# Query preparation and query projection of the sparse attention pipeline moved one tile earlier on TensorE and ScalarE

A Trainium2 kernel in raw Bass, reviewed for correctness before it was run.

## The reference

~~~python
import numpy as np
import jax
import jax.numpy as jnp
def _softmax(x, axis=-1):
    return jax.nn.softmax(x, axis=axis)
def _gelu(x):
    return jax.nn.gelu(x, approximate=True)
def _silu(x):
    return jax.nn.silu(x)
def _sigmoid(x):
    return jax.nn.sigmoid(x)
def _layernorm(x, axis=-1, eps=1e-05):
    m = jnp.mean(x, axis=axis, keepdims=True)
    v = jnp.var(x, axis=axis, keepdims=True)
    return (x - m) / jnp.sqrt(v + eps)
def _scatter_add(tgt, idx, src, axis=0):
    return tgt.at[idx].add(src)
def _segment_sum(src, seg, n):
    return jax.ops.segment_sum(src, seg, n)
kernel_name = 'mk_adj_resnorm_d1_adj_r2_83be5f'
def setup_inputs(seed: int=0):
    np.random.seed(seed)
    _w = jnp.asarray
    def _rec_inputs():
        import jax
        import jax.numpy as jnp
        _gk = jax.random.key(seed)
        x = -0.0005207 + 1.001 * jax.random.normal(jax.random.fold_in(_gk, 1), (4096, 256), jnp.float32)
        _a = jax.random.bernoulli(jax.random.fold_in(_gk, 2), 0.000488281, (4096, 4096))
        _af = _a.astype(jnp.float32)
        adj = _af
        return (x, adj)
    x, adj = _rec_inputs()
    def _L0_gnn_setup():
        import jax, jax.numpy as jnp
        import numpy as np
        N = 2048
        INPUT_DIM = 256
        KEY_DIM = 64
        OUT_DIM = 256
        N_HEADS = 8
        def _xavier_normal(key, shape, gain):
            fan_in, fan_out = (shape[-2], shape[-1])
            std = gain * (2.0 / (fan_in + fan_out)) ** 0.5
            return jax.random.normal(key, shape, dtype=jnp.float32) * std
        key = jax.random.key(seed)
        kx, ka, kk, kq, kv, ko = jax.random.split(key, 6)
        gain = 2.0 ** 0.5
        node_matrix = jax.random.normal(kx, (N, INPUT_DIM), dtype=jnp.float32)
        adjacency_matrix = jax.random.randint(ka, (N, N), 0, 2).astype(jnp.float32)
        Wks = _xavier_normal(kk, (N_HEADS, INPUT_DIM, KEY_DIM), gain)
        Wqs = _xavier_normal(kq, (N_HEADS, INPUT_DIM, KEY_DIM), gain)
        Wvs = _xavier_normal(kv, (N_HEADS, INPUT_DIM, KEY_DIM), gain)
        Wo = _xavier_normal(ko, (N_HEADS, KEY_DIM, OUT_DIM), gain)
        return {'node_matrix': node_matrix, 'adjacency_matrix': adjacency_matrix, 'Wks': Wks, 'Wqs': Wqs, 'Wvs': Wvs, 'Wo': Wo}
    _L0_gnn_all = _L0_gnn_setup()
    _L0_gnn_in = {k: v for k, v in _L0_gnn_all.items() if k in ('Wks', 'Wqs', 'Wvs', 'Wo')}
    del _L0_gnn_all
    return {'x': x, 'adj': adj, 'L0_gnn_Wks': _L0_gnn_in['Wks'], 'L0_gnn_Wqs': _L0_gnn_in['Wqs'], 'L0_gnn_Wvs': _L0_gnn_in['Wvs'], 'L0_gnn_Wo': _L0_gnn_in['Wo']}
def reference(x, adj, L0_gnn_Wks, L0_gnn_Wqs, L0_gnn_Wvs, L0_gnn_Wo):
    import jax
    import jax.numpy as jnp
    def _L0_gnn_ref(node_matrix, adjacency_matrix, Wks, Wqs, Wvs, Wo):
        import jax, jax.numpy as jnp
        import numpy as np
        N = 2048
        INPUT_DIM = 256
        KEY_DIM = 64
        OUT_DIM = 256
        N_HEADS = 8
        def _xavier_normal(key, shape, gain):
            fan_in, fan_out = (shape[-2], shape[-1])
            std = gain * (2.0 / (fan_in + fan_out)) ** 0.5
            return jax.random.normal(key, shape, dtype=jnp.float32) * std
        n = adjacency_matrix.shape[0]
        adj = jnp.maximum(adjacency_matrix, jnp.eye(n, dtype=adjacency_matrix.dtype))
        keys = jnp.einsum('nj,hjk->hnk', node_matrix, Wks)
        queries = jnp.einsum('nj,hjk->hnk', node_matrix, Wqs)
        values = jnp.einsum('nj,hjk->hnk', node_matrix, Wvs)
        key_dim = Wks.shape[-1]
        atts = jnp.einsum('hqk,hmk->hqm', queries, keys) / key_dim ** 0.5
        atts = atts - 1e+16 * (1.0 - adj)[None, :, :]
        atts = jax.nn.softmax(atts, axis=-1)
        return jnp.einsum('hqm,hmk,hko->qo', atts, values, Wo)
    x = _layernorm(x + _L0_gnn_ref(x, adj, L0_gnn_Wks, L0_gnn_Wqs, L0_gnn_Wvs, L0_gnn_Wo), axis=-1)
    return x
_drawn_inputs = setup_inputs
def setup_inputs(seed=0):
    import zlib
    import numpy as np
    out = dict(_drawn_inputs(seed))
    spreads = {}
    factors = {}
    for name, (base, spread) in spreads.items():
        noise = np.random.default_rng([zlib.crc32(name.encode()), seed]).standard_normal(out[name].shape)
        drawn = base * np.exp(spread * noise) if base else spread * noise
        out[name] = jnp.asarray(drawn.astype(out[name].dtype))
    for name, factor in factors.items():
        out[name] = (out[name] * factor).astype(out[name].dtype)
    return out
~~~

## The kernel before

This version passed the check below.

Parts that the change does not touch are left out, as marked.

~~~python
import numpy as np
import concourse.bass as bass
from concourse import mybir
from contextlib import ExitStack
def graph_attention_resnorm_kernel(nc, x, adj, wks, wqs, wvs, wo, out):
    fp32 = mybir.dt.float32
    bf16 = mybir.dt.bfloat16
    i32 = mybir.dt.int32
    u32 = mybir.dt.uint32
    ALU = mybir.AluOpType
    ACT = mybir.ActivationFunctionType
    AX = mybir.AxisListType
    P = 128
    N, D = x.shape
    H, _, KD = wks.shape
    HK = H * KD
    T = N // P
    DC = D // P
    HC = HK // P
    EPS = 1e-5
    BIG = 1e16
    SCALE = float(KD) ** -0.5
    BANK = 512
    NB = N // BANK
    DIGITS = N // BANK
    KEY = BANK
    SEGS = 4
    SEG = BANK // SEGS
    LEVELS = 3
    BIAS = 127 * KEY
    NEAR = 16
    CAND = LEVELS * SEGS * 8
    GT = 16
    G = T // GT
    CAPS = [12, 5, 5, 4, 4, 4, 3, 3, 3, 3, 2, 2, 2, 2, 2, 1]
    LIMITS = [(0, 1, 12), (1, 3, 5), (3, 6, 4), (6, 10, 3), (10, 15, 2), (15, 16, 1)]
    ORDER = [15, 14, 13, 12, 11, 10, 9, 8, 0, 7, 6, 5, 4, 3, 2, 1] + [GT + i for i in (1, 2, 3, 4, 5, 6, 7, 0, 8, 9, 10, 11, 12, 13, 14, 15)]
    CAP = [CAPS[i % GT] for i in ORDER]
    SLOTS = 25
# ... lines 40 to 47 left out
    ROOM = rooms()
    PIECE = 6
    TURNS, TILES, SCANS, BATCH = 4, 8, 6, 3
    EARLY = TURNS * SCANS
    BATCHES = [(a, min(BATCH, T - a)) for a in range(0, T, BATCH)]
    STEPS = 4 + 4 * LEVELS + 1 + 3 * BATCH + 3
    NBAD = 2 * len(BATCHES) + G * len(LIMITS)
    RING = 8
    SIDES = 4
    RESULTS = 6
    LAG = 7
    SORT_AT = 8
    ORDER_AT = 12
    LISTS_AT = 13
    HALF = N // 2
    kv = nc.dram_tensor("kv_table", (N, 2 * HK), fp32, kind="Internal").ap()
    order = nc.dram_tensor("order_table", (N, 1 + NEAR), i32, kind="Internal").ap()
    ctx = ExitStack()
    with ctx:
        def sb(name, shape, dt=fp32):
            return ctx.enter_context(nc.sbuf_tensor(name, shape, dt))
        def sem(name):
            return ctx.enter_context(nc.semaphore(name))
# ... lines 71 to 152 left out
        banks = [ctx.enter_context(nc.psum_tensor(f"bank{i}", [P, BANK], fp32)) for i in range(8)]
        PACK, XT, KV = 0, 2, 4
        XQ_PS, OT_PS, Q_PS, O_PS, Y_PS = 2, 3, 4, 6, 7
# ... lines 156 to 279 left out
        def _(sp):
# ... lines 281 to 296 left out
            def turn(i, first=False, last=False):
                for e in range(TILES):
                    n = i * TILES + e
                    if not (last and e == TILES - 1):
                        if not (first and e < 3):
                            sp.wait_ge(rows_out[(e + 1) % 4], i * 32 + ((e + 1) // 4) * 16)
                        sp.dma_start(row[:, (e + 1) % 4, 2 * HK:], x_v[n + 1, :, :]).then_inc(x_in[(e + 1) % 4], 16)
                    j = scanned(e)
                    if j is not None:
                        load_adj(i * SCANS + j + 1, (j + 1) % 2, first=(first and j == 0))
                    if not (first and e < 2):
                        store(n - 2, (e - 2) % 4)
            def read_order(g):
# ... lines 310 to 327 left out
                with sp.Fori(0, H) as h:
                    sp.wait_ge(g_head_done, h * T + 1)
                    sp.dma_start(vh[:], kv_h[:, :, H + h, :]).then_inc(g_head_in, 16)
                    sp.dma_start(woh[:], wo[h, :, :]).then_inc(g_head_in, 16)
                    sp.dma_start(wqh[:], wqs[h, :, :].rearrange("(c p) k -> p c k", p=P)).then_inc(g_head_in, 16)
                    with sp.Fori(0, NB) as b:
                        sp.wait_ge(g_kT_ps, h * NB + b + 1)
                        sp.dma_start(k_nat[:], kv_b[b, :, :, h, :]).then_inc(g_k_in, 16)
                    with sp.Fori(0, T) as t:
                        sp.wait_ge(g_qT_ps, h * T + t + 1)
                        sp.dma_start(x_nat[:], x_v[t, :, :]).then_inc(g_q_in, 16)
                        sp.wait_ge(g_pT_ps, (h * T + t) * NB + 1)
                        sp.dma_start(logits[:], adj_t[t, :, :]).then_inc(g_adj_in, 16)
                with sp.Fori(0, T) as t:
                    sp.wait_ge(g_ln, t + 1)
                    sp.dma_start(out_t[t, :, :], res[:, t, :]).then_inc(g_out, 16)
                sp.wait_ge(g_out, 16 * T)
        @block.gpsimd
        def _(pool):
            nc.gpsimd.memset(ident[:], 0.0).then_inc(ident_zero, 1)
            nc.gpsimd.iota(column[0:1, :], [[256, BANK // 256], [0, 256]], base=0, channel_multiplier=0,
                           allow_small_or_imprecise_dtypes=True).then_inc(column_ok, 1)
            nc.gpsimd.iota(column_lo[:], [[0, BANK // 256], [1, 256]], base=0, channel_multiplier=0,
                           allow_small_or_imprecise_dtypes=True).then_inc(column_ok, 1)
            pool.wait_ge(ident_zero, 1)
            nc.gpsimd.affine_select(out=ident[:], in_=ident[:], compare_op=ALU.not_equal, fill=1.0, base=0,
                                    pattern=[[-1, P]], channel_multiplier=1).then_inc(ident_ok, 1)
            nc.gpsimd.memset(before[:], 0.0).then_inc(before_zero, 1)
            nc.gpsimd.memset(ones[:], 1.0).then_inc(sort_consts, 1)
            nc.gpsimd.iota(degrees[:], [[-1, NEAR], [0, GT]], base=NEAR, channel_multiplier=0,
                           allow_small_or_imprecise_dtypes=True).then_inc(sort_consts, 1)
            nc.gpsimd.iota(nodes[:], [[P, T]], base=0, channel_multiplier=1).then_inc(sort_consts, 1)
            pool.wait_ge(before_zero, 1)
            nc.gpsimd.affine_select(out=before[:], in_=before[:], compare_op=ALU.is_gt, fill=-1.0, base=0,
                                    pattern=[[1, P]], channel_multiplier=-1).then_inc(sort_consts, 1)
            nc.gpsimd.memset(arena[:], 0.0).then_inc(arena_zero, 1)
            pool.wait_ge(arena_zero, 1)
            def write_order(g):
                pool.wait_ge(rank_ok, g + 1)
                for i in range(g * GT, (g + 1) * GT):
                    nc.gpsimd.indirect_dma_start(order[:, :], bass.IndirectOffsetOnAxis(ap=rank[:, i:i + 1], axis=0),
                                                 rec[:, i, :], None).then_inc(order_out, 16)
            write_order(0)
            for b in range(4):
                pool.wait_ge(rows_out[b], 16 * (T // 4))
            def fetch(t):
                place = ORDER[t]
                pool.wait_ge(near_ok, t // GT + 1)
                if t >= RING:
                    pool.wait_ge(joined, t - RING + 1)
                nc.gpsimd.indirect_dma_start(xq[:, t % RING, :], None, x[:, :],
                                             bass.IndirectOffsetOnAxis(ap=near[:, place, 0:1], axis=0)).then_inc(xq_in[t % RING], 16)
                if ROOM[t][1]:
                    pool.wait_ge(pv_ps, ROOM[t][1])
                for a in range(CAP[t]):
                    nc.gpsimd.indirect_dma_start(gathered(t)[:, a, :], None, kv[:, :],
                                                 bass.IndirectOffsetOnAxis(ap=near[:, place, 1 + a:2 + a], axis=0),
                                                 bounds_check=N - 1, oob_is_err=False).then_inc(kv_in[t % RING], 16)
            def give(t):
                pool.wait_ge(normed, t + 1)
                nc.gpsimd.indirect_dma_start(out[:, :], bass.IndirectOffsetOnAxis(ap=near[:, ORDER[t], 0:1], axis=0),
                                             joined_sb[:, t % RESULTS, :], None).then_inc(given[t % RESULTS], 16)
            for t in range(T + LAG):
                if t < T:
                    fetch(t)
                if t == ORDER_AT:
                    write_order(1)
                if t >= LAG:
                    give(t - LAG)
            for b in range(RESULTS):
                pool.wait_ge(given[b], 16 * len(range(b, T, RESULTS)))
            pool.sem_inc(sparse_done, 1)
        @block.tensor
        def _(pe):
            pe.wait_ge(ident_ok, 1)
            pe.wait_ge(digits_ok, 2 + DIGITS)
            pe.wait_ge(w_in, 16 * 2 * DC)
            def pack(t, b, first=False):
                pe.wait_ge(diag_ok, t + 1)
                if not first:
                    pe.wait_ge(keys_ok, t - 1)
                packed_ps = banks[PACK + b][:]
                halves = adj_sb[:, b, :, :].rearrange("p h m -> p (h m)").bitcast(bf16).rearrange("p (m two) -> p m two", two=2)
                for k in range(DIGITS):
                    last = nc.tensor.matmul(packed_ps, digit[:, k, :], halves[:, k * BANK:(k + 1) * BANK, 1],
                                            start=(k == 0), stop=False)
                last.then_inc(adj_used, 1)
                nc.tensor.matmul(packed_ps, ones2[:], column[:], start=False, stop=True).then_inc(packed, 1)
            def project(n, b, x_loads, first=False):
                pe.wait_ge(x_in[b], x_loads * 16)
                for c in range(DC):
                    last = nc.tensor.transpose(banks[XT + b % 2][:, c * P:(c + 1) * P],
                                               row[:, b, 2 * HK + c * P:2 * HK + (c + 1) * P], ident[:])
                last.then_inc(xT_ps, 1)
                pe.wait_ge(xT_ok, n + 1)
                for j in range(2):
                    if not first:
                        pe.wait_ge(kv_copied, n * 2 - 3 + j)
                    for c in range(DC):
                        last = nc.tensor.matmul(banks[KV + 2 * (b % 2) + j][:], xT[:, b % 2, c, :],
                                                w[:, c, j * HK:(j + 1) * HK], start=(c == 0), stop=(c == DC - 1))
                    last.then_inc(kv_ps, 1)
            def places(g):
                flat = onehot[:].rearrange("p d t -> p (d t)")
                pe.wait_ge(onehot_ok, g + 1)
                nc.tensor.matmul(banks[PACK][:, 0:NEAR * GT], ones[:], flat, start=True, stop=True)
                nc.tensor.matmul(banks[PACK][:, NEAR * GT:2 * NEAR * GT], before[:], flat, start=True,
                                 stop=True).then_inc(place_ps, 1)
            def turn(i, first=False, last=False):
                for e in range(TILES):
                    project(i * TILES + e, e % 4, i * (TILES // 4) + e // 4 + 1, first=(first and e < 2))
                    if first and e == 0:
                        pe.wait_ge(column_in, 16)
                    j = scanned(e)
                    if j is not None:
                        if last and j == 4:
                            pe.wait_ge(rank_ok, 1)
                        pack(i * SCANS + j, j % 2, first=(first and j < 2))
                    if last and e == 3:
                        pe.wait_ge(keys_ok, i * SCANS + 3)
                        places(0)
            pe.wait_ge(sort_consts, 4)
            every_turn(pe, turn, lambda: None)
            def turned(t):
                pe.wait_ge(xq_in[t % RING], (t // RING + 1) * 16)
                for c in range(DC):
                    last = nc.tensor.transpose(banks[XQ_PS][:, c * P:(c + 1) * P], xq[:, t % RING, c * P:(c + 1) * P], ident[:])
                last.then_inc(xqT_ps, 1)
            def query(t):
                if t >= 2:
                    pe.wait_ge(shifted, t - 1)
                pe.wait_ge(xqT_ok, t + 1)
                for c in range(DC):
                    last = nc.tensor.matmul(banks[Q_PS + t % 2][:], xT[:, 0, c, :], w[:, c, 2 * HK:],
                                            start=(c == 0), stop=(c == DC - 1))
                last.then_inc(q_ps, 1)
            def accumulate(t):
                pe.wait_ge(weighted, t + 1)
                v = gathered(t)
                for a in range(CAP[t]):
                    last = nc.tensor.matmul(banks[O_PS][:], ident[:], v[:, a, HK:], start=(a == 0), stop=(a == CAP[t] - 1))
                last.then_inc(pv_ps, 1)
            def turn_sum(t):
                pe.wait_ge(o_copied, t + 1)
                for k in range(HC):
                    last = nc.tensor.transpose(banks[OT_PS][:, k * P:(k + 1) * P], o_sb[:, k * P:(k + 1) * P], ident[:])
                last.then_inc(oT_ps, 1)
            def project_sum(t):
                if t:
                    pe.wait_ge(joined, t)
                pe.wait_ge(oT_copied, t + 1)
                for k in range(HC):
                    last = nc.tensor.matmul(banks[Y_PS][:, 0:D], oT_sb[:, k, :], wo_sb[:, k, :],
                                            start=(k == 0), stop=(k == HC - 1))
                last.then_inc(y_ps, 1)
            pe.wait_ge(wq_in, 16 * DC)
            pe.wait_ge(wo_in, 16)
            pe.wait_ge(kv_copied, 2 * T)
            for t in range(2):
                turned(t)
                query(t)
            turned(2)
            for v in range(T + 1):
                if v:
                    accumulate(v - 1)
                if v and v + 1 < T:
                    query(v + 1)
                if EARLY + v < T:
                    pack(EARLY + v, (EARLY + v) % 2)
                if v == SORT_AT:
                    places(1)
                if v:
                    turn_sum(v - 1)
                if v and v + 2 < T:
                    turned(v + 2)
                if v:
                    project_sum(v - 1)
            pe.wait_ge(bad_ok, 1)
            nc.tensor.matmul(banks[PACK][:, 0:NBAD], ones_f[:, 0:P], bad[:], start=True, stop=True).then_inc(bad_ps, 1)
            pe.wait_ge(flag_ok, 1)
            crowded = pe.value_load(flag[0:1, 0:1], min_val=0, max_val=1 << 20)
            pe.wait_ge(sparse_done, 1)
            with pe.If(crowded > 0):
                for count in (g_head_done, g_kT_ps, g_qT_ps, g_pT_ps, g_pv, g_s_ps):
                    pe.sem_inc(count, 1)
                with pe.Fori(0, H) as h:
                    with pe.Fori(0, NB) as b:
                        pe.wait_ge(g_k_in, (h * NB + b + 1) * 16)
                        pe.wait_ge(g_kT_ok, h * NB + b + 1)
                        pe.sem_inc(passed_pe, 1)
                        for j in range(4):
                            last = nc.tensor.transpose(banks[0][0:KD, j * P:(j + 1) * P], k_nat[:, j, :], ident[:])
                        last.then_inc(g_kT_ps, 1)
                    pe.wait_ge(g_kT_ok, (h + 1) * NB + 1)
                    pe.wait_ge(g_head_in, (h + 1) * 48)
                    pe.sem_inc(passed_pe, 1)
                    with pe.Fori(0, T) as t:
                        n = h * T + t
                        pe.wait_ge(g_q_in, (n + 1) * 16)
                        pe.sem_inc(passed_pe, 1)
                        for c in range(DC):
                            last = nc.tensor.transpose(banks[1][:, c * P:(c + 1) * P], x_nat[:, c * P:(c + 1) * P], ident[:])
                        last.then_inc(g_qT_ps, 1)
                        pe.wait_ge(g_xT_ok, n + 1)
                        pe.sem_inc(passed_pe, 1)
                        for c in range(DC):
                            last = nc.tensor.matmul(banks[0][0:KD, 0:P], wqh[:, c, :], x_natT[:, c, :],
                                                    start=(c == 0), stop=(c == DC - 1))
                        last.then_inc(g_q_ps, 1)
                        pe.wait_ge(g_qT_ok, n + 1)
                        for c in range(NB):
                            if c < 2:
                                pe.wait_ge(g_logits, n * NB + 1)
                            else:
                                pe.wait_ge(g_logits, n * NB + c - 1 + 1)
                            nc.tensor.matmul(banks[2 + c % 2][:], qT[:], kT[:, c * BANK:(c + 1) * BANK],
                                             start=True, stop=True).then_inc(g_s_ps, 1)
                        pe.wait_ge(g_exp, n + 1)
                        pe.wait_ge(g_o, n + 1)
                        for c in range(NB):
                            if c < 2:
                                pe.wait_ge(g_pT_ok, n * NB + 1)
                            else:
                                pe.wait_ge(g_pT_ok, n * NB + c - 1 + 1)
                            for j in range(4):
                                last = nc.tensor.transpose(banks[4 + c % 2][:, j * P:(j + 1) * P],
                                                           logits[:, (4 * c + j) * P:(4 * c + j + 1) * P], ident[:])
                            last.then_inc(g_pT_ps, 1)
                            pe.wait_ge(g_pT_ok, n * NB + c + 1 + 1)
                            for j in range(4):
                                last = nc.tensor.matmul(banks[6][:, 0:KD], pT[:, c % 2, j * P:(j + 1) * P], vh[:, 4 * c + j, :],
                                                        start=(c + j == 0), stop=(c == NB - 1 and j == 3))
                            last.then_inc(g_pv, 1)
                        pe.wait_ge(g_o, n + 1 + 1)
                        pe.sem_inc(passed_pe, 1)
                        nc.tensor.transpose(banks[1][0:KD, 0:P], o_n[:], ident[:]).then_inc(g_oT_ps, 1)
                        pe.wait_ge(g_oT_ok, n + 1)
                        pe.wait_ge(g_res, n + 1)
                        nc.tensor.matmul(banks[7][:, 0:D], oT[:], woh[:], start=True, stop=True).then_inc(g_head_done, 1)
        @block.scalar
        def _(act):
            nc.scalar.preload_act_table_set("natural_log_exp_and_others")
            def turn(i, first=False, last=False):
                for e in range(TILES):
                    n = i * TILES + e
                    act.wait_ge(xT_ps, n + 1)
                    if not (first and e < 2):
                        act.wait_ge(kv_ps, n * 2 - 2)
                    nc.scalar.copy(xT[:, e % 2, :, :],
                                   banks[XT + e % 2][:, 0:D].rearrange("p (c q) -> p c q", c=DC)).then_inc(xT_ok, 1)
                    if not (first and e < 4):
                        act.wait_ge(rows_out[e % 4], i * 32 + (e // 4) * 16)
                    for j in range(2):
                        act.wait_ge(kv_ps, n * 2 + j + 1)
                        nc.scalar.copy(row[:, e % 4, j * HK:(j + 1) * HK], banks[KV + 2 * (e % 2) + j][:]).then_inc(kv_copied, 1)
            every_turn(act, turn, lambda: None)
            act.wait_ge(eps_ok, 1)
            def turned(t):
                act.wait_ge(xqT_ps, t + 1)
                if t == 0:
                    act.wait_ge(kv_ps, 2 * T)
                nc.scalar.copy(xT[:, 0, :, :], banks[XQ_PS][:, 0:D].rearrange("p (c q) -> p c q", c=DC)).then_inc(xqT_ok, 1)
            def weights(t):
                s = t % SIDES
                act.wait_ge(shifted, t + 1)
                nc.scalar.activation(pr[:, s, 0:CAP[t], :], lg[:, s, 0:CAP[t], :], ACT.Exp).then_inc(exps, 1)
            def copies(t):
                act.wait_ge(pv_ps, t + 1)
                nc.scalar.copy(o_sb[:], banks[O_PS][:]).then_inc(o_copied, 1)
                act.wait_ge(oT_ps, t + 1)
                nc.scalar.copy(oT_sb[:].rearrange("p c q -> p (c q)"), banks[OT_PS][:]).then_inc(oT_copied, 1)
            def deviation(t):
                s = t % SIDES
                act.wait_ge(moments, t + 1)
                nc.scalar.activation(lnv[:, s, :], mv4[:, s, 1:2], ACT.Ln, bias=eps[:, 0:1]).then_inc(ln_ok, 1)
                act.wait_ge(ln_ok, t + 1)
                nc.scalar.activation(rs4[:, s, :], lnv[:, s, :], ACT.Exp, scale=-0.5).then_inc(rs_ok, 1)
            for t in range(3):
                turned(t)
            for v in range(T + 2):
                if v < T:
                    weights(v)
                if 1 <= v <= T:
                    copies(v - 1)
                if v and v + 2 < T:
                    turned(v + 2)
                if v >= 2:
                    deviation(v - 2)
            act.wait_ge(flag_ok, 1)
            crowded = act.value_load(flag[0:1, 0:1], min_val=0, max_val=1 << 20)
            act.wait_ge(sparse_done, 1)
            with act.If(crowded > 0):
                for count in (g_kT_ok, g_pT_ok):
                    act.sem_inc(count, 1)
                with act.Fori(0, H) as h:
                    with act.Fori(0, NB) as b:
                        act.wait_ge(g_kT_ps, h * NB + b + 1 + 1)
                        act.wait_ge(g_head_done, h * T + 1)
                        nc.scalar.copy(kT[:, bass.ds(b * BANK, BANK)], banks[0][0:KD, :]).then_inc(g_kT_ok, 1)
                    with act.Fori(0, T) as t:
                        n = h * T + t
                        act.wait_ge(g_qT_ps, n + 1 + 1)
                        nc.scalar.copy(x_natT[:].rearrange("p c q -> p (c q)"), banks[1][:, 0:D]).then_inc(g_xT_ok, 1)
                        act.wait_ge(g_q_ps, n + 1)
                        act.wait_ge(g_s_ps, n * NB + 1)
                        nc.scalar.copy(qT[:], banks[0][0:KD, 0:P]).then_inc(g_qT_ok, 1)
                        act.wait_ge(g_max, n + 1)
                        nc.scalar.activation(logits[:], logits[:], ACT.Exp, bias=nmax[:, 0:1],
                                             accum_out=rsum[:, 0:1]).then_inc(g_exp, 1)
                        for c in range(NB):
                            act.wait_ge(g_pT_ps, n * NB + c + 1 + 1)
                            if c < 2:
                                act.wait_ge(g_pv, n * NB + 1)
                            else:
                                act.wait_ge(g_pv, n * NB + c - 1 + 1)
                            nc.scalar.copy(pT[:, c % 2, :], banks[4 + c % 2][:]).then_inc(g_pT_ok, 1)
                        act.wait_ge(g_oT_ps, n + 1)
                        nc.scalar.copy(oT[:], banks[1][0:KD, 0:P]).then_inc(g_oT_ok, 1)
                act.wait_ge(eps_ok, 1)
                with act.Fori(0, T) as t:
                    act.wait_ge(g_mv, t + 1)
                    nc.scalar.activation(std[:], mv[:, 1:2], ACT.Sqrt, bias=eps[:, 0:1]).then_inc(g_std, 1)
        @block.vector
        def _(dve):
            nc.vector.memset(ones2[:], 1.0).then_inc(digits_ok, 1)
            nc.vector.memset(ones_f[:], 1.0).then_inc(digits_ok, 1)
            nc.vector.memset(eps[:], EPS).then_inc(eps_ok, 1)
            dve.wait_ge(ident_ok, 1)
            for k in range(DIGITS):
                nc.vector.tensor_scalar(digit[:, k, :], ident[:], float(KEY << k), None, ALU.mult).then_inc(digits_ok, 1)
            nc.vector.memset(base[:], 0.0).then_inc(base_ok, 1)
            dve.wait_ge(sort_consts, 4)
            nc.vector.tensor_copy(rec[:, :, 0], nodes[:]).then_inc(named, 1)
            def itself(t, b, loads):
                dve.wait_ge(adj_in[b], loads * 16)
                d = adj_sb[:, b, :, :].rearrange("p h m -> p (h m)")[:, bass.ds(t * P, P)]
                nc.vector.tensor_tensor(d, d, ident[:], ALU.max).then_inc(diag_ok, 1)
            def largest(t, b, j):
                dve.wait_ge(packed, t + 1)
                dve.sem_inc(passed_dve, 1)
                for e in range(SEGS):
                    last = nc.vector.max(keys[:, j, e * 8:(e + 1) * 8], banks[PACK + b][:, e * SEG:(e + 1) * SEG])
                last.then_inc(keys_ok, 1)
            def decode(i, size=BATCH):
                n = [0]
                of = slice(0, size)
                tiles = bass.ds(i * BATCH, size)
                def count(ins):
                    n[0] += 1
                    ins.then_inc(decoded, 1)
                def settle():
                    dve.wait_ge(decoded, i * STEPS + n[0])
                dve.wait_ge(keys_ok, i * BATCH + size)
                count(nc.vector.tensor_scalar(col[:, of], keys[:, of], KEY - 1, None, ALU.bitwise_and))
                count(nc.vector.tensor_scalar(bits[:, of], keys[:, of], KEY.bit_length() - 1, None, ALU.logical_shift_right))
                settle()
                count(nc.vector.tensor_copy(val[:, 0, of, :], bits[:, of]))
                eighth = bits[:, of].rearrange("p t (g e) -> p t g e", e=8)[:, :, :, 7]
                count(nc.vector.tensor_reduce(crowd[:, bass.ds(i, 1)], eighth, AX.XY, ALU.max))
                settle()
                for lv in range(LEVELS):
                    raw = val[:, lv, of, :].bitcast(i32)
                    count(nc.vector.tensor_scalar(power[:, of], raw, 0x7F800000, None, ALU.bitwise_and))
                    count(nc.vector.tensor_scalar(expo[:, of], raw, 23, None, ALU.logical_shift_right))
                    settle()
                    count(nc.vector.scalar_tensor_tensor(out=cand[:, of, lv * SEGS * 8:(lv + 1) * SEGS * 8], in0=expo[:, of],
                                                         scalar=float(KEY), in1=col[:, of], op0=ALU.mult, op1=ALU.add))
                    count(nc.vector.tensor_tensor(val[:, lv + 1, of, :], val[:, lv, of, :], power[:, of].bitcast(fp32),
                                                  ALU.subtract))
                    settle()
                count(nc.vector.tensor_reduce(crowd[:, bass.ds(i + len(BATCHES), 1)], val[:, LEVELS, of, :], AX.XY, ALU.max))
                dve.sem_inc(passed_dve, 1)
                for j in range(size):
                    count(nc.vector.max(top[:, j, 0:8], cand[:, j, :]))
                settle()
                dve.sem_inc(passed_dve, 1)
                for j in range(size):
                    count(nc.vector.match_replace(cand2[:, j, :], top[:, j, 0:8], cand[:, j, :], 0.0))
                settle()
                dve.sem_inc(passed_dve, 1)
                for j in range(size):
                    count(nc.vector.max(top[:, j, 8:16], cand2[:, j, :]))
                settle()
                count(nc.vector.tensor_scalar(rec[:, tiles, 1:], top[:, of], float(-BIAS), None, ALU.add))
                count(nc.vector.tensor_scalar(listed[:, of], top[:, of], float(BIAS), None, ALU.is_ge))
                settle()
                count(nc.vector.tensor_reduce(degree[:, tiles], listed[:, of], AX.X, ALU.add))
                assert n[0] == STEPS - 3 * (BATCH - size)
            def count_degrees(g):
                done = [(i + 1) * STEPS - 3 * (BATCH - size) for i, (a, size) in enumerate(BATCHES) if a < (g + 1) * GT]
                dve.wait_ge(decoded, done[-1])
                nc.vector.tensor_tensor(onehot[:], degree[:, g * GT:(g + 1) * GT].unsqueeze(1).to_broadcast([P, NEAR, GT]),
                                        degrees[:], ALU.is_equal).then_inc(onehot_ok, 1)
            def find_places(g):
                flat = place[:].rearrange("p d t -> p (d t)")
                n = NEAR * GT
                def settled(k):
                    dve.wait_ge(placed, g * 3 + k)
                dve.wait_ge(base_ok, g + 1)
                dve.wait_ge(place_ps, g + 1)
                nc.vector.tensor_tensor_scan(flat, ones_f[:, 0:n], banks[PACK][:, 0:n], base[:, 0:1], ALU.mult,
                                             ALU.add).then_inc(placed, 1)
                settled(1)
                nc.vector.tensor_scalar(base[:], base[:], float(GT * P), None, ALU.add).then_inc(base_ok, 1)
                nc.vector.tensor_tensor(flat, flat, banks[PACK][:, n:2 * n], ALU.add).then_inc(placed, 1)
                settled(2)
                nc.vector.tensor_tensor(flat, flat, onehot[:].rearrange("p d t -> p (d t)"), ALU.mult).then_inc(placed, 1)
                settled(3)
                dve.wait_ge(named, 1)
                with nc.allow_low_precision(reason="whole numbers below N"):
                    nc.vector.tensor_reduce(rank[:, g * GT:(g + 1) * GT], place[:].rearrange("p d t -> p t d"), AX.X,
                                            ALU.add).then_inc(rank_ok, 1)
            def lists(g):
                ts = slice(g * GT, (g + 1) * GT)
                dve.wait_ge(order_in, g * 16 + 16)
                nc.vector.scalar_tensor_tensor(out=near[:, ts, :], in0=srt[:, ts, :], scalar=-1.0, in1=srt[:, ts, :],
                                               op0=ALU.mult, op1=ALU.max).then_inc(near_ok, 1)
                nc.vector.tensor_scalar(mask[:, ts, :], srt[:, ts, 1:], 0.0, -BIG, ALU.is_lt, ALU.mult).then_inc(mask_ok, 1)
                for n, (t0, t1, c) in enumerate(LIMITS):
                    k = g * len(LIMITS) + n
                    nc.vector.tensor_reduce(excess[:, k:k + 1], srt[:, g * GT + t0:g * GT + t1, 1 + c], AX.X,
                                            ALU.max).then_inc(excess_ok, 1)
            def scan(i, j, last=False):
                itself(i * SCANS + j + 1, (j + 1) % 2, i * (SCANS // 2) + (j + 1) // 2 + 1)
                largest(i * SCANS + j, j % 2, j % BATCH)
            def turn(i, first=False, last=False):
                for j in range(SCANS):
                    scan(i, j)
                    if j == BATCH - 1:
                        if last:
                            find_places(0)
                        decode(i * (SCANS // BATCH))
                if not last:
                    decode(i * (SCANS // BATCH) + 1)
            itself(0, 0, 1)
            every_turn(dve, turn, lambda: count_degrees(0))
            lists(0)
            decode(TURNS * (SCANS // BATCH) - 1)
            def score(t):
                s = t % SIDES
                c = CAP[t]
                k = gathered(t)[:, :, 0:HK]
                q = banks[Q_PS + t % 2][:]
                dve.wait_ge(q_ps, t + 1)
                dve.wait_ge(kv_in[t % RING], 16 * sum(CAP[t % RING:t + 1:RING]))
                done = sum(-(-CAP[i] // PIECE) for i in range(t))
                for a in range(0, c, PIECE):
                    b = min(a + PIECE, c)
                    if done:
                        dve.wait_ge(scores, done)
                    done += 1
# ... lines 779 to 899 left out
_INS = ['x', 'adj', 'L0_gnn_Wks', 'L0_gnn_Wqs', 'L0_gnn_Wvs', 'L0_gnn_Wo']
def kernel(**inputs):
# ... lines 902 to 907 left out
    for name in _INS:
        a = _np.ascontiguousarray(inputs[name])
        arrays[f"in_{name}_dram"] = a
        args.append(nc.dram_tensor(f"in_{name}_dram", a.shape, _mybir.dt.from_np(a.dtype), kind="ExternalInput").ap())
    shape = inputs['x'].shape
    args.append(nc.dram_tensor("out_0_dram", shape, _mybir.dt.float32, kind="ExternalOutput").ap())
# ... lines 914 to 917 left out
~~~

## The change

The sparse phase handles 32 sorted tiles in a software pipeline over TensorE, ScalarE, VectorE and GpSimd. The change issues the query projection as `query(v + 2)` and the transpose of gathered rows as `turned(v + 3)`, one trip earlier than before, and drops the special case for trip 0. VectorE should then find the next query already in PSUM when it reaches `score`, instead of waiting behind the previous tile's accumulation. ScalarE's copy of the transposed rows moves by the same trip so that the two engines stay in step.

~~~diff
--- before.py
+++ after.py
@@ -489,18 +489,18 @@
             turned(2)
             for v in range(T + 1):
                 if v:
                     accumulate(v - 1)
-                if v and v + 1 < T:
-                    query(v + 1)
+                if v + 2 < T:
+                    query(v + 2)
                 if EARLY + v < T:
                     pack(EARLY + v, (EARLY + v) % 2)
                 if v == SORT_AT:
                     places(1)
                 if v:
                     turn_sum(v - 1)
-                if v and v + 2 < T:
-                    turned(v + 2)
+                if v + 3 < T:
+                    turned(v + 3)
                 if v:
                     project_sum(v - 1)
             pe.wait_ge(bad_ok, 1)
             nc.tensor.matmul(banks[PACK][:, 0:NBAD], ones_f[:, 0:P], bad[:], start=True, stop=True).then_inc(bad_ps, 1)
@@ -608,10 +608,10 @@
                 if v < T:
                     weights(v)
                 if 1 <= v <= T:
                     copies(v - 1)
-                if v and v + 2 < T:
-                    turned(v + 2)
+                if v + 3 < T:
+                    turned(v + 3)
                 if v >= 2:
                     deviation(v - 2)
             act.wait_ge(flag_ok, 1)
             crowded = act.value_load(flag[0:1, 0:1], min_val=0, max_val=1 << 20)
~~~

## The check

The check is the build for the chip, then a run in the instruction-level simulator with its race detector on. The run must end, and the outputs must be finite and agree with the reference within bounds. The ways it can end:

A. it passes
B. a data race: two accesses to the same memory (SBUF, PSUM or DRAM) that nothing orders, a PSUM bank conflict among them
C. a semaphore race: a wait that different increments can meet, or an increment or clear that is not ordered with a wait and can change what the wait sees
D. deadlock or hang: instructions wait on each other for ever, whether the build finds the cycle, the simulator stops, or the run times out
E. NaN or inf turns up in an output or on the way
F. wrong values: finite, but they differ from the reference by more than the check allows
G. a read of memory that was never written or still holds another tile's data, or an access out of bounds
H. the build refuses the kernel: no space, an operand or instruction that the hardware rules do not allow, or a check of the builder such as low-precision accumulation
I. the chip stops the program with an error

## The review, before the run

**Counts and coverage.** Before the loop come turned 0, query 0, turned 1, query 1 and turned 2. Trip v now issues query v+2 and turned v+3, so queries 2..31 and turns 3..31 each occur once. ScalarE turns 0..2 before its loop and v+3 inside it, also once each. The totals of `xqT_ps`, `xqT_ok` and `q_ps` do not change.

**Bank 2 and `xT[:, 0]`.** TensorE still strictly alternates turned(t), query(t), turned(t+1). `pe.wait_ge(xqT_ok, t + 1)` in query(t) means that ScalarE has emptied bank 2 before turned(t+1) refills it. ScalarE overwrites `xT[:, 0]` only after `xqT_ps` reaches t+2. TensorE raises that after query(t)'s matmuls, in program order. Safe.

**Query banks 4 and 5.** query(v+2) reuses the bank of query(v) behind `pe.wait_ge(shifted, t - 1)`, which is `shifted >= v+1`, so score(v) is finished. Safe.

**The `xq` ring.** It has eight places. Refilling waits for `joined >= t - RING + 1`, so three tiles of lead fit. The `xq_in` targets, `(t // RING + 1) * 16`, are unchanged.

**Numerics, shapes and dtypes.** No operand changes. PACK banks 0 and 1 and banks 3, 6 and 7 keep their guards.

**Progress.** This is the risk, because TensorE executes its waits in order. turned(v+3) now stands between accumulate(v-1) and accumulate(v). At that point `pv_ps` is v.

turned(v+3) waits for the `xq` gather of fetch(v+3). GpSimd is in order too, so all of fetch(v+2) must be issued first, including `pool.wait_ge(pv_ps, ROOM[t][1])`. The new order therefore needs ROOM[t][1] <= t-2. The old order, with turned(v+2) in trip v, needed only ROOM[t][1] <= t-1.

`rooms()` is not shown, but `CAP` and `SLOTS = 25` are. Through `ORDER`, CAP for tiles 0..8 is 1, 2, 2, 2, 2, 2, 3, 3, 12. Placed consecutively, tiles 0..7 take slots 0–17, with tile 6 in 11–13 and tile 7 in 14–16.

Tile 8 needs 12 contiguous slots and only 8 remain at the end. The window 0–11 still touches tile 6 in slot 11, and every other window touches tile 6 or 7 as well. So ROOM[8][1] is 7, both for a ring allocator and for an earliest-free one. Filling from the top gives 7 by symmetry.

- Old: turned(9) ran in trip 7 after accumulate(6), when `pv_ps` was 7. It just fitted.
- New: turned(9) runs in trip 6 after accumulate(5), when `pv_ps` is 6.

The cycle is then closed:
- TensorE in turned(9) waits for `xq_in[1] >= 32`.
- That needs fetch(9) on GpSimd.
- GpSimd is still inside fetch(8), waiting for `pv_ps >= 7`.
- Only accumulate(6), in TensorE's trip 7, can supply that.

The `xq` gather of fetch(8) is issued before its room wait, so turned(8) still succeeds. Tile 9 is the first to be caught.

**Other tightened margins.** query(v+2) now needs score(v) before `pack(EARLY + v, ...)`. If the hidden VectorE loop runs `largest` for scan 24 before score(0), TensorE stops in trip 0. turned(16) moves to trip 13 and needs `near_ok >= 2` from lists(1), placed by `LISTS_AT = 13`. That works only if VectorE does not wait there for project_sum(12). Both places depend on lines that are not shown, and both would also end in a hang.

**Least trust.** The least trustworthy place is `turned(v + 3)` on TensorE against the arena wait in `fetch`. Only an allocator that kept slots 0–11 or an equal window clear of tiles 6 and 7 would escape. Nothing visible suggests such planning.

Chances: A 9%, B 2%, C 1%, D 85%, E 0.5%, F 1%, G 0.5%, H 0.5%, I 0.5%.

Forecast: D.

## The result

The version deadlocked.

~~~text
DeadlockException: Deadlock detected!
simulate(): machine quiescent with 24 timeline(s) still parked — deadlock:
  core 0 I-2047: parked on DeviceAcquire { device: Engine { engine: PE, component: WAIT_STAGE }, role: OTHER, parts: DeviceParts { mask: 65535, mode: 0 } }
  core 0 I-2047: parked on SemWait { wait: SyncWait { sync_type: semaphore, id: 181, ant_name: Some("xq_in1"), wait_mode: sem_ge_imm, wait_value: Some(32), wait_reg: None }, receive_overhead_ns: 29 }
  core 0 I-2048: parked on DeviceAcquire { device: Engine { engine: PE, component: WAIT_STAGE }, role: OTHER, parts: DeviceParts { mask: 65535, mode: 0 } }
  core 0 I-2050: parked on DeviceAcquire { device: Engine { engine: PE, component: WAIT_STAGE }, role: OTHER, parts: DeviceParts { mask: 65535, mode: 0 } }
  core 0 I-3211: parked on SemWait { wait: SyncWait { sync_type: semaphore, id: 131, ant_name: Some("xqT_ps"), wait_mode: sem_ge_imm, wait_value: Some(10), wait_reg: None }, receive_overhead_ns: 8 }
  core 0 I-3213: parked on DeviceAcquire { device: Engine { engine: Activation, component: WAIT_STAGE }, role: OTHER, parts: DeviceParts { mask: 65535, mode: 0 } }
  core 0 I-3215: parked on DeviceAcquire { device: Engine { engine: Activation, component: WAIT_STAGE }, role: OTHER, parts: DeviceParts { mask: 65535, mode: 0 } }
  core 0 I-3217: parked on DeviceAcquire { device: Engine { engine: Activation, component: WAIT_STAGE }, role: OTHER, parts: DeviceParts { mask: 65535, mode: 0 } }
  core 0 I-3219: parked on DeviceAcquire { device: Engine { engine: Activation, component: WAIT_STAGE }, role: OTHER, parts: DeviceParts { mask: 65535, mode: 0 } }
  core 0 I-3221: parked on DeviceAcquire { device: Engine { engine: Activation, component: WAIT_STAGE }, role: OTHER, parts: DeviceParts { mask: 65535, mode: 0 } }
  core 0 I-3223: parked on DeviceAcquire { device: Engine { engine: Activation, component: WAIT_STAGE }, role: OTHER, parts: DeviceParts { mask: 65535, mode: 0 } }
  core 0 I-3225: parked on DeviceAcquire { device: Engine { engine: Activation, component: WAIT_STAGE }, role: OTHER, parts: DeviceParts { mask: 65535, mode: 0 } }
  core 0 I-3227: parked on DeviceAcquire { device: Engine { engine: Activation, component: WAIT_STAGE }, role: OTHER, parts: DeviceParts { mask: 65535, mode: 0 } }
  core 0 I-3235: parked on DeviceAcquire { device: Engine { engine: Activation, component: ISSUE_QUEUE }, role: OTHER, parts: DeviceParts { mask: 65535, mode: 0 } }
  core 0 I-399: parked on SemWait { wait: SyncWait 
~~~

## The repair

A later version passed the same check. Against the failing version:

~~~diff
--- before.py
+++ after.py
@@ -49,18 +49,19 @@
     PIECE = 6
     TURNS, TILES, SCANS, BATCH = 4, 8, 6, 3
     EARLY = TURNS * SCANS
     BATCHES = [(a, min(BATCH, T - a)) for a in range(0, T, BATCH)]
     STEPS = 4 + 4 * LEVELS + 1 + 3 * BATCH + 3
     NBAD = 2 * len(BATCHES) + G * len(LIMITS)
     RING = 8
     SIDES = 4
     RESULTS = 6
+    X_AHEAD = 2
     LAG = 7
     SORT_AT = 8
     ORDER_AT = 12
     LISTS_AT = 13
     HALF = N // 2
     kv = nc.dram_tensor("kv_table", (N, 2 * HK), fp32, kind="Internal").ap()
     order = nc.dram_tensor("order_table", (N, 1 + NEAR), i32, kind="Internal").ap()
     ctx = ExitStack()
     with ctx:
@@ -364,36 +365,42 @@
             pool.wait_ge(arena_zero, 1)
             def write_order(g):
                 pool.wait_ge(rank_ok, g + 1)
                 for i in range(g * GT, (g + 1) * GT):
                     nc.gpsimd.indirect_dma_start(order[:, :], bass.IndirectOffsetOnAxis(ap=rank[:, i:i + 1], axis=0),
                                                  rec[:, i, :], None).then_inc(order_out, 16)
             write_order(0)
             for b in range(4):
                 pool.wait_ge(rows_out[b], 16 * (T // 4))
-            def fetch(t):
+            def fetch_x(t):
                 place = ORDER[t]
                 pool.wait_ge(near_ok, t // GT + 1)
                 if t >= RING:
                     pool.wait_ge(joined, t - RING + 1)
                 nc.gpsimd.indirect_dma_start(xq[:, t % RING, :], None, x[:, :],
                                              bass.IndirectOffsetOnAxis(ap=near[:, place, 0:1], axis=0)).then_inc(xq_in[t % RING], 16)
+            def fetch(t):
+                place = ORDER[t]
                 if ROOM[t][1]:
                     pool.wait_ge(pv_ps, ROOM[t][1])
                 for a in range(CAP[t]):
                     nc.gpsimd.indirect_dma_start(gathered(t)[:, a, :], None, kv[:, :],
                                                  bass.IndirectOffsetOnAxis(ap=near[:, place, 1 + a:2 + a], axis=0),
                                                  bounds_check=N - 1, oob_is_err=False).then_inc(kv_in[t % RING], 16)
             def give(t):
                 pool.wait_ge(normed, t + 1)
                 nc.gpsimd.indirect_dma_start(out[:, :], bass.IndirectOffsetOnAxis(ap=near[:, ORDER[t], 0:1], axis=0),
                                              joined_sb[:, t % RESULTS, :], None).then_inc(given[t % RESULTS], 16)
+            for t in range(X_AHEAD):
+                fetch_x(t)
             for t in range(T + LAG):
+                if t + X_AHEAD < T:
+                    fetch_x(t + X_AHEAD)
                 if t < T:
                     fetch(t)
                 if t == ORDER_AT:
                     write_order(1)
                 if t >= LAG:
                     give(t - LAG)
             for b in range(RESULTS):
                 pool.wait_ge(given[b], 16 * len(range(b, T, RESULTS)))
             pool.sem_inc(sparse_done, 1)
@@ -492,22 +499,22 @@
                     accumulate(v - 1)
                 if v + 2 < T:
                     query(v + 2)
                 if EARLY + v < T:
                     pack(EARLY + v, (EARLY + v) % 2)
                 if v == SORT_AT:
                     places(1)
                 if v:
                     turn_sum(v - 1)
+                if v:
+                    project_sum(v - 1)
                 if v + 3 < T:
                     turned(v + 3)
-                if v:
-                    project_sum(v - 1)
             pe.wait_ge(bad_ok, 1)
             nc.tensor.matmul(banks[PACK][:, 0:NBAD], ones_f[:, 0:P], bad[:], start=True, stop=True).then_inc(bad_ps, 1)
             pe.wait_ge(flag_ok, 1)
             crowded = pe.value_load(flag[0:1, 0:1], min_val=0, max_val=1 << 20)
             pe.wait_ge(sparse_done, 1)
             with pe.If(crowded > 0):
                 for count in (g_head_done, g_kT_ps, g_qT_ps, g_pT_ps, g_pv, g_s_ps):
                     pe.sem_inc(count, 1)
                 with pe.Fori(0, H) as h:
~~~

## Which parts matter

Each of these was run through the same check:

- only the part of the repair at lines 58 to 58 (from `LAG = 7`) of the failing version: deadlocked, as before
- only the part of the repair at lines 380 to 380 (from `if ROOM[t][1]:`) of the failing version: failed with a data race ("RaceCondition: Single-core race (core 0) / WRITE(near) without proper synchronization with prior op READ(near) that updates kv_in0 to 16, but this WRITE only waited on kv_in0 >= 0. / Prior Instruction I-588 :  PL DMACopy out=[dt.float32@arena_set:[[25600, 128], [1, 1024]]] in=[dt.float32@kv_table_set:[[1024, 4096], [1, 1024]], dt.int32@near_set+256:[[544, 128], [1, 1]], R[Pool_val_4095_586]] queue=qPoolDynamic mode=Copy oob_is_err=False cce_op=AluOpType.bypass single_packet=False ant_dge_precooked=False  update:S[kv_in0]+=16")
- only the part of the repair at lines 501 to 504 (from `if v + 3 < T:`) of the failing version: deadlocked, as before
- the repair without its part at lines 390 to 391 (from `for t in range(T + LAG):`) of the failing version: failed with a data race ("RaceCondition: Single-core race (core 0) / WRITE(near) without proper synchronization with prior op READ(near) that updates kv_in0 to 16, but this WRITE only waited on kv_in0 >= 0. / Prior Instruction I-588 :  PL DMACopy out=[dt.float32@arena_set:[[25600, 128], [1, 1024]]] in=[dt.float32@kv_table_set:[[1024, 4096], [1, 1024]], dt.int32@near_set+256:[[544, 128], [1, 1]], R[Pool_val_4095_586]] queue=qPoolDynamic mode=Copy oob_is_err=False cce_op=AluOpType.bypass single_packet=False ant_dge_precooked=False  update:S[kv_in0]+=16")
- the repair without its part at lines 501 to 504 (from `if v + 3 < T:`) of the failing version: passed the check

## Why

**Where TensorE stopped.** The message parks TensorE on `xq_in1` with `wait_value: Some(32)`. `turned(t)` waits for `xq_in[t % RING]` to reach `(t // RING + 1) * 16`. With RING = 8, index 1 and value 32 give t = 9 only. The changed loop issues `turned(v + 3)`, so this is trip 6. ScalarE is parked on `xqT_ps` at 10, which is `t + 1` in its own `turned(9)`. It waits for the transpose that TensorE has not done.

**Code order.** In trip 6 TensorE has passed `accumulate(v - 1)`, which is accumulate(5), so `pv_ps` can reach 6. accumulate(6) is in trip 7, behind the parked wait.

On GpSimd, `fetch(t)` issues the x gather of tile t, then waits for room, then issues the kv gathers. TensorE has already passed turned(8), so the x gather of tile 8 was issued. Between it and the x gather of tile 9 stand, in program order:
- `pool.wait_ge(pv_ps, ROOM[t][1])` of fetch(8), with 12 kv gathers behind it;
- give(1), which waits for `normed` at 2;
- the `near_ok` wait of fetch(9), already met for earlier tiles, and its wait for `joined` at 2.

**The cycle.** CAP for tiles 0 to 8 is 1, 2, 2, 2, 2, 2, 3, 3, 12. Placed consecutively, tiles 0 to 7 fill slots 0–16 of 25, with tile 6 in 11–13. Eight slots remain, and any window of 12 contiguous slots covers at least one of 11, 12 and 13. Tile 8 therefore has to wait until tile 6 is accumulated, which is `pv_ps` at 7.

TensorE in turned(9) waits for the x gather of tile 9. That gather sits behind fetch(8)'s room wait on GpSimd. That wait needs accumulate(6), which sits behind turned(9) on TensorE.

Before the change, turned(9) ran in trip 7 after accumulate(6), with `pv_ps` at 7. The passing run therefore also bounds this room value at 7 from above.

**What cures it.** The repair splits the x gather into `fetch_x` and issues it two tiles ahead. The x gather of tile 9 now goes out at the start of GpSimd's trip 7, before fetch(7), fetch(8) and give(1). In general, tile u's x gather stands behind the room wait of fetch(u-3) at the latest. turned(u) runs in trip u-3, when u-3 tiles are accumulated, and fetch(u-3) can need no more than that. This is a cure: the cycle no longer exists.

**What the part runs decide.**
- Moving `project_sum` before `turned` has nothing to do with it. Alone it deadlocked as before, and the repair without it passed.
- `X_AHEAD = 2` alone only defines a name.
- The part at line 380 alone (a second `def fetch(t):` head, which leaves the x gather and its waits in a function that no call reaches), and the repair without the `fetch_x` calls, both ended in a race on `near`. In both, no call runs the `near_ok` wait, so the kv gathers read `near` with nothing ordering them after its write. Definition, split and calls belong together.

**Not settled.** The printed text breaks off inside I-399, before any wait that can be identified as GpSimd's, and `rooms()` is left out. The room wait is derived from CAP and SLOTS on the premise of consecutive placement and contiguous slots. The repair also moves the gather ahead of give(1), so the runs alone do not separate the two. Against give(1): ScalarE passed deviation(1) in its trip 3, so only the hidden VectorE code could delay `normed`. The `joined` wait stays in front of the gather in the passing run, so it is not the holder. A lead of one tile (`X_AHEAD = 1`) was not run.

## On a chip

If the cycle is the one derived above, it would hang on a chip too: the cycle consists of semaphore waits and in-order instruction streams in the code, and it does not depend on timing. The Trainium skill, "Debugging Trainium Hangs", lists an unsatisfiable set of semaphore waits among the causes of kernel hangs; the run on the chip itself is not run.

## The review in hindsight

The forecast was right. The deciding step was placing `turned(v + 3)` against the room wait in GpSimd's order: "The new order therefore needs ROOM[t][1] <= t-2." With tile 8's 12 slots this named tile 9, trip 6 and `xq_in[1] >= 32`, and the tool printed that wait.

There are two real flaws. "tiles 0..7 take slots 0–17" should read 0–16, as its own "tile 7 in 14–16" and "only 8 remain" show. It also closed the cycle without naming the other waits between the x gathers of tiles 8 and 9, namely give(1) on `normed` and fetch(9) on `near_ok` and `joined`. `if t >= LAG:` followed by `give(t - LAG)` shows the first.

The two "other tightened margins" did not bite. The repair without the `project_sum` move keeps both new positions, `query(v + 2)` and `turned(v + 3)`, and passed. There GpSimd's early x gathers were part of the version.

## What to carry to other kernels

When a consumer is moved earlier on one in-order engine, list every wait that stands before its producer on the other engine, including waits that serve a different buffer. Compare the value each of those waits needs with the value the consumer's engine has signalled, or has let other engines signal, by its new position; a value that was only just reached at the old position is no longer reached after a move of one trip. If a small early load shares a function with a large load that waits for space, consider issuing it separately and further ahead; check that its own slot-reuse wait still goes with it and that the readiness wait both loads relied on still stands in front of every reader: the two runs in which no call runs the `near_ok` wait ended in a race instead of the deadlock.
